# A change to a kernel

A Trainium2 kernel in Tile. Each change is traced through the code before it is run; then its result is given, and at the end why.

## The inputs

From the reference program:

~~~python
kernel_name = 'mk_perceiver_d1_seqx_r2_40a6de'
~~~

The reference program's inputs, by name, type and shape:

~~~text
x: float32 [4, 128, 512]
ctx_1024: float32 [4, 2048, 512]
L0_xattn_Wq: float32 [512, 512]
L0_xattn_bq: float32 [512]
L0_xattn_Wk: float32 [512, 512]
L0_xattn_bk: float32 [512]
L0_xattn_Wv: float32 [512, 512]
L0_xattn_bv: float32 [512]
L0_xattn_Wo: float32 [512, 512]
L0_xattn_bo: float32 [512]
L0_attn_Wq: float32 [512, 512]
L0_attn_Wk: float32 [512, 512]
L0_attn_Wv: float32 [512, 512]
L0_attn_Eq: float32 [129, 32]
L0_attn_Ek: float32 [129, 32]
L0_attn_Ev: float32 [129, 32]
L0_ffn_Wq: float32 [512, 512]
L0_ffn_bq: float32 [512]
L0_ffn_Wk: float32 [512, 512]
L0_ffn_bk: float32 [512]
L0_ffn_Wv: float32 [512, 512]
L0_ffn_bv: float32 [512]
L0_ffn_Wp: float32 [512, 512]
L0_ffn_bp: float32 [512]
L0_ffn_Wr: float32 [15, 512]
L0_ffn_br: float32 [15]
L0_ffn_Ws: float32 [2, 512]
L0_ffn_bs: float32 [2]
L0_ffn_temperature: float32 [16, 1, 1]
L0_ffn_query_embedding: float32 [16, 1, 32]
~~~

## The kernel

This version passes the check below.

~~~python
import math
from contextlib import ExitStack
import concourse.bass as bass
import concourse.tile as tile
from concourse import mybir
from concourse.masks import make_identity
from concourse._compat import with_exitstack
F32 = mybir.dt.float32
AF = mybir.ActivationFunctionType
ALU = mybir.AluOpType
AX = mybir.AxisListType
@with_exitstack
def perceiver_layer(ctx: ExitStack, tc: tile.TileContext, a: dict, out: bass.AP):
    nc = tc.nc
    P = 128
    B, T, D = a["x"].shape
    H = 16
    HD = D // H
    C = D // P
    NH = P // HD
    NK = a["ctxT"].shape[0]
    NF = H * B
    NR = a["attn_Ek"].shape[0]
    MAXD = (NR - 1) // 2
    SCALE = 1.0 / math.sqrt(HD)
    PSUM = bass.MemoryType.PSUM
    const = ctx.enter_context(tc.tile_pool(name="const", bufs=1))
    wpool = ctx.enter_context(tc.tile_pool(name="w", bufs=3))
    xpool = ctx.enter_context(tc.tile_pool(name="x", bufs=1))
    tpool = ctx.enter_context(tc.tile_pool(name="xT", bufs=1))
    tmp = ctx.enter_context(tc.tile_pool(name="tmp", bufs=2))
    small = ctx.enter_context(tc.tile_pool(name="small", bufs=2))
    dram = ctx.enter_context(tc.tile_pool(name="dram", bufs=1, space=bass.MemoryType.DRAM))
    def load_w(name, eng):
        w = wpool.tile([P, C, D], F32, tag="w", name=f"w_{name}")
        eng.dma_start(out=w, in_=a[name].rearrange("(c p) o -> p c o", p=P))
        return w
    def load_const(name, shape, src, pool=const):
        t = pool.tile(shape, F32, tag=name, name=name)
        nc.gpsimd.dma_start(out=t, in_=src)
        return t
    def load_row(name, n, pool=const):
        return load_const(f"row_{name}", [P, n], a[name].partition_broadcast(P), pool)
    s1 = ctx.enter_context(ExitStack())
    ctp = s1.enter_context(tc.tile_pool(name="s1_ct", bufs=3))
    cts = {}
    def load_ctx(n):
        cts[n] = ctp.tile([P, C, B * T], F32, tag="ct", name=f"ct{n}")
        return cts[n]
    wk = wpool.tile([P, C, D], F32, tag="w", name="w_xattn_Wk")
    load_ctx(0)
    for k in range(C):
        nc.sync.dma_start(out=cts[0][:, k, :], in_=a["ctxT"][0, :, k, :])
        nc.scalar.dma_start(out=wk[:, k, :], in_=a["xattn_Wk"][k * P : (k + 1) * P, :])
    bk = load_const("bk", [P, C], a["xattn_bk"])
    bq = load_const("bq", [P, C], a["xattn_bq"])
    x1 = xpool.tile([P, B, D], F32, tag="x", name="x1")
    for b in range(B):
        nc.sync.dma_start(out=x1[:, b, :], in_=a["x"][b])
    wq = load_w("xattn_Wq", nc.scalar)
    wv = load_w("xattn_Wv", nc.sync)
    bv_row = load_row("xattn_bv", D)
    nc.sync.dma_start(out=load_ctx(1), in_=a["ctxT"][1])
    ident = const.tile([P, P], F32, tag="ident", name="ident")
    make_identity(nc, ident)
    eps = const.tile([P, 1], F32, tag="eps", name="eps")
    nc.gpsimd.memset(eps, 1e-5)
    bo_row = load_row("xattn_bo", D)
    fbk = load_const("fbk", [P, C], a["ffn_bk"])
    temp = load_row("ffn_temperature", H)
    es, es_last = {}, {}
    for n in ("Ek", "Eq", "Ev"):
        es[n] = const.tile([NR - 1, HD], F32, tag=n, name=f"e_{n}")
        nc.gpsimd.dma_start(out=es[n], in_=a[f"attn_{n}"][0 : NR - 1, :])
        es_last[n] = const.tile([1, HD], F32, tag=f"{n}_last", name=f"e_{n}_last")
        nc.gpsimd.dma_start(out=es_last[n], in_=a[f"attn_{n}"][NR - 1 : NR, :])
    sp = const.tile([P, H], F32, tag="sp", name="sp")
    def softplus():
        spa = small.tile([P, H], F32, tag="spa", name="spa")
        nc.vector.tensor_scalar_mul(spa, temp, -1.0)
        nc.vector.tensor_tensor(spa, spa, temp, ALU.max)
        nc.scalar.activation(spa, spa, AF.Exp, scale=-1.0)
        nc.vector.tensor_scalar_add(spa, spa, 1.0)
        nc.scalar.activation(spa, spa, AF.Ln)
        nc.vector.tensor_scalar_max(sp, temp, 0.0)
        nc.vector.tensor_tensor(sp, sp, spa, ALU.add)
    NG4 = NH
    WS = 2 * T + NG4
    tabk = const.tile([P, 2 * T], F32, tag="tabk", name="tabk")
    tabq = const.tile([P, 2 * T], F32, tag="tabq", name="tabq")
    pos = const.tile([P, T], F32, tag="pos", name="pos")
    ev_dram = dram.tile([2 * T, HD], F32, tag="ev_dram", name="ev_dram")
    pos_dram = dram.tile([1, 2 * T], F32, tag="pos_dram", name="pos_dram")
    def relative_tables(rel, bank):
        sel = {}
        for rev in (True, False):
            lo, hi = T - 1 - MAXD + NG4 - 1, T - 1 + MAXD + NG4 - 1
            s = rel.tile([NR - 1, WS], F32, tag=f"sel{rev}", name=f"sel{rev}")
            e = rel.tile([1, WS], F32, tag=f"sel_last{rev}", name=f"sel_last{rev}")
            nc.gpsimd.memset(s, 0.0)
            nc.gpsimd.affine_select(
                out=s,
                in_=s,
                compare_op=ALU.not_equal,
                fill=1.0,
                base=-hi if rev else lo,
                pattern=[[1 if rev else -1, WS]],
                channel_multiplier=1,
            )
            nc.gpsimd.memset(e, 0.0)
            first, last = slice(0, lo + 1), slice(hi, WS)
            nc.gpsimd.memset(s[0:1, last if rev else first], 1.0)
            nc.gpsimd.memset(e[:, first if rev else last], 1.0)
            sel[rev] = s, e
        ones = rel.tile([HD, 1], F32, tag="ones", name="ones")
        nc.gpsimd.memset(ones, 1.0)
        flip = rel.tile([P, T], F32, tag="flip", name="flip")
        nc.gpsimd.memset(flip, 0.0)
        nc.gpsimd.affine_select(
            out=flip,
            in_=flip,
            compare_op=ALU.not_equal,
            fill=1.0,
            base=1 - T,
            pattern=[[1, T]],
            channel_multiplier=1,
        )
        yield
        def table(name, rev):
            ps = bank(f"t{name}{rev}")[0:HD, 0:WS]
            nc.tensor.matmul(ps, lhsT=es[name], rhs=sel[rev][0], start=True, stop=False)
            nc.tensor.matmul(ps, lhsT=es_last[name], rhs=sel[rev][1], start=False, stop=True)
            return ps
        for tab, name, rev in ((tabq, "Eq", False), (tabk, "Ek", True)):
            ps = table(name, rev)
            for g in range(NG4):
                at = NG4 - 1 - g
                nc.scalar.copy(tab[g * HD : (g + 1) * HD, :], ps[:, at : at + 2 * T])
        ekf = rel.tile([HD, 2 * T], F32, tag="ekf", name="ekf")
        nc.scalar.copy(ekf, table("Ek", False)[:, NG4 - 1 : NG4 - 1 + 2 * T])
        nc.gpsimd.tensor_tensor(ekf, ekf, tabq[0:HD, :], ALU.mult)
        for k in range(2):
            ps = bank(f"tev{k}")[:, 0:HD]
            cols = slice(NG4 - 1 + k * P, NG4 - 1 + (k + 1) * P)
            nc.tensor.matmul(ps, lhsT=sel[True][0][:, cols], rhs=es["Ev"], start=True, stop=False)
            nc.tensor.matmul(ps, lhsT=sel[True][1][:, cols], rhs=es_last["Ev"], start=False, stop=True)
            evs = rel.tile([P, HD], F32, tag=f"evs{k}", name=f"evs{k}")
            nc.scalar.copy(evs, ps)
            nc.sync.dma_start(out=ev_dram[k * P : (k + 1) * P, :], in_=evs)
        yield
        ps = bank("pps")
        nc.tensor.matmul(ps[0:1, 0 : 2 * T], lhsT=ones, rhs=ekf, start=True, stop=True)
        prow = rel.tile([1, 2 * T], F32, tag="prow", name="prow")
        nc.scalar.copy(prow, ps[0:1, 0 : 2 * T])
        nc.sync.dma_start(out=pos_dram, in_=prow)
        posr = rel.tile([P, T], F32, tag="posr", name="posr")
        nc.sync.dma_start(out=posr, in_=bass.AP(pos_dram.tensor, pos_dram.offset, [[1, P], [1, T]]))
        yield
        ps = bank("pflip")[:, 0:T]
        nc.tensor.matmul(ps, lhsT=posr, rhs=flip, start=True, stop=True)
        nc.scalar.copy(pos, ps)
        yield
    def layernorm_T(xt, pool, n):
        st = small.tile([P, B, 6], F32, tag="st", name=f"st{n}")
        mv = small.tile([P, B, 2], F32, tag="mv", name=f"mv{n}")
        for b in range(B):
            nc.vector.bn_stats(st[:, b, :], xt[:, b, :])
            nc.vector.bn_aggr(mv[:, b, :], st[:, b, :])
        rstd = small.tile([P, B], F32, tag="rstd", name=f"rstd{n}")
        nc.scalar.activation(rstd, mv[:, :, 1], AF.Sqrt, bias=eps)
        nc.vector.reciprocal(rstd, rstd)
        xT = tpool.tile([P, C, B * T], F32, tag="xT", name=f"xT{n}")
        for b in range(B):
            xn = tmp.tile([P, D], F32, tag="xn", name=f"xn{n}_{b}")
            nc.vector.tensor_scalar(
                xn, xt[:, b, :], mv[:, b, 0:1], rstd[:, b : b + 1], ALU.subtract, ALU.mult
            )
            transpose_to(xT[:, :, b * T : (b + 1) * T], xn, pool, f"xT{n}_{b}")
        return xT
    def transpose_to(dst, src, pool, n):
        ps = pool.tile([P, C * P], F32, tag="ps", name=f"ps_{n}")
        for c in range(C):
            nc.tensor.transpose(ps[:, c * P : (c + 1) * P], src[:, c * P : (c + 1) * P], ident)
        nc.scalar.copy(dst, ps.rearrange("p (c t) -> p c t", c=C))
    def project_T(ps, w, src, c):
        for k in range(C):
            nc.tensor.matmul(
                ps, lhsT=w[:, k, c * P : (c + 1) * P], rhs=src[:, k, :], start=(k == 0), stop=(k == C - 1)
            )
    def project(ps, w, src, b):
        for k in range(C):
            nc.tensor.matmul(
                ps, lhsT=src[:, k, b * T : (b + 1) * T], rhs=w[:, k, :], start=(k == 0), stop=(k == C - 1)
            )
    with s1:
        big = s1.enter_context(tc.tile_pool(name="s1", bufs=1))
        ktp = s1.enter_context(tc.tile_pool(name="s1_kt", bufs=4))
        vp = s1.enter_context(tc.tile_pool(name="s1_v", bufs=9))
        sc = s1.enter_context(tc.tile_pool(name="s1_sc", bufs=10))
        red = s1.enter_context(tc.tile_pool(name="s1_red", bufs=1))
        ps_g = s1.enter_context(tc.tile_pool(name="s1_ps", bufs=2, space=PSUM))
        ps_s = s1.enter_context(tc.tile_pool(name="s1_ps_s", bufs=1, space=PSUM))
        ps_o = s1.enter_context(tc.tile_pool(name="s1_ps_o", bufs=1, space=PSUM))
        ps_m = s1.enter_context(tc.tile_pool(name="s1_ps_m", bufs=1, space=PSUM))
        s1.enter_context(tc.manual_schedule())
        def bank(n):
            return ps_g.tile([P, 512], F32, tag="ps", name=f"ps_{n}")
        def banks(n):
            return ps_s.tile([P, NH, B * T], F32, tag="pss", name=f"ps4_{n}")
        HALF = NH * B * T // 2
        stat = ps_m.tile([P, 4, T], F32, tag="stat", name="stat")
        kT, v, sg, pss, mxs, sms, zs = {}, {}, {}, {}, {}, {}, {}
        def keys(n, c):
            ps = bank(f"k{n}_{c}")
            project_T(ps, wk, cts[n], c)
            keys_out(n, c, ps)
        def keys_out(n, c, ps):
            kT[n, c] = ktp.tile([P, B * T], F32, tag="kT", name=f"kT{n}_{c}")
            nc.scalar.activation(kT[n, c], ps, AF.Identity, bias=bk[:, c : c + 1])
        def values(n, b):
            v[n, b] = vp.tile([P, D], F32, tag="v", name=f"v{n}_{b}")
            ps = bank(f"v{n}_{b}")
            project(ps, wv, cts[n], b)
            nc.scalar.copy(v[n, b], ps)
            nc.gpsimd.tensor_tensor(v[n, b], v[n, b], bv_row, ALU.add)
        def scores(n, c):
            ps = banks(f"s{n}_{c}")
            for b in range(B):
                cols = slice(b * T, (b + 1) * T)
                for i in range(NH):
                    rows = slice(i * HD, (i + 1) * HD)
                    nc.tensor.matmul(
                        ps[:, i, cols], lhsT=kT[n, c][rows, cols], rhs=qT[rows, c, cols], start=True, stop=True
                    )
            pss[n, c] = ps.rearrange("p i f -> p (i f)")
            sg[n, c] = sc.tile([P, NH * B * T], F32, tag="sg", name=f"sg{n}_{c}")
            nc.scalar.copy(sg[n, c], pss[n, c])
        def largest(n, c):
            lo, hi = pss[n, c][:, 0:HALF], pss[n, c][:, HALF:]
            if c == 0:
                mxs[n] = red.tile([P, HALF], F32, tag="mx", name=f"mx{n}")
                nc.vector.tensor_tensor(mxs[n], sg[n, c][:, 0:HALF], hi, ALU.max)
            else:
                nc.vector.tensor_tensor(mxs[n], mxs[n], lo, ALU.max)
                nc.vector.tensor_tensor(mxs[n], mxs[n], hi, ALU.max)
        def fold_tail(eng, t, out, op):
            w = HALF // 2
            while w > T:
                eng.tensor_tensor(t[:, 0:w], t[:, 0:w], t[:, w : 2 * w], op)
                w //= 2
            eng.tensor_tensor(out, t[:, 0:w], t[:, w : 2 * w], op)
        def largest_tail(n):
            fold_tail(nc.vector, mxs[n], stat[:, n % 2, :], ALU.max)
        def over(n, c, row, op):
            g = sg[n, c].rearrange("p (f q) -> p f q", q=T)
            nc.vector.tensor_tensor(g, g, stat[:, row, :].unsqueeze(1).to_broadcast([P, NH * B, T]), op)
        def shifted(n, c):
            over(n, c, n % 2, ALU.subtract)
        def scaled(n, c):
            over(n, c, 2 + n % 2, ALU.mult)
        def exponentials_of(n, c):
            nc.scalar.activation(sg[n, c], sg[n, c], AF.Exp, scale=SCALE)
        def fold(eng, t, g, first):
            if first:
                eng.tensor_tensor(t, g[:, 0:HALF], g[:, HALF:], ALU.add)
            else:
                eng.tensor_tensor(t, t, g[:, 0:HALF], ALU.add)
                eng.tensor_tensor(t, t, g[:, HALF:], ALU.add)
        def total(n, c):
            if c == 0:
                sms[n] = red.tile([P, HALF], F32, tag="sm", name=f"sm{n}")
            fold(nc.gpsimd, sms[n], sg[n, c], c == 0)
        def total_tail(eng, n):
            zs[n] = small.tile([P, T], F32, tag="z", name=f"z{n}")
            fold_tail(eng, sms[n], zs[n], ALU.add)
        def inverse(n):
            nc.vector.reciprocal(stat[:, 2 + n % 2, :], zs[n])
        pso = {}
        def attend(n, c):
            pso[n, c] = ps = ps_o.tile([P, B * T], F32, tag="pso", name=f"pso{n}_{c}")
            for b in range(B):
                for i in range(NH):
                    h = c * NH + i
                    f = i * B + b
                    nc.tensor.matmul(
                        ps[i * HD : (i + 1) * HD, b * T : (b + 1) * T],
                        lhsT=v[n, b][:, h * HD : (h + 1) * HD],
                        rhs=sg[n, c][:, f * T : (f + 1) * T],
                        start=True,
                        stop=True,
                    )
        def accumulate(n, c):
            if n == 0:
                nc.vector.tensor_copy(acc[:, c, :], pso[n, c])
            else:
                nc.vector.tensor_tensor(acc[:, c, :], pso[n, c], acc[:, c, :], ALU.add)
        ps = banks("k0")
        for k in range(C):
            for c in range(C):
                nc.tensor.matmul(
                    ps[:, c, :],
                    lhsT=wk[:, k, c * P : (c + 1) * P],
                    rhs=cts[0][:, k, :],
                    start=(k == 0),
                    stop=(k == C - 1),
                )
        xT = layernorm_T(x1, ps_g, 0)
        for c in range(C):
            keys_out(0, c, ps[:, c, :])
        qT = big.tile([P, C, B * T], F32, tag="qT", name="qT")
        for c in range(C):
            ps = bank(f"q{c}")
            project_T(ps, wq, xT, c)
            nc.scalar.activation(qT[:, c, :], ps, AF.Identity, bias=bq[:, c : c + 1])
        wo = load_w("xattn_Wo", nc.scalar)
        acc = tpool.tile([P, C, B * T], F32, tag="xT", name="acc")
        for b in range(B):
            nc.gpsimd.tensor_tensor(x1[:, b, :], x1[:, b, :], bo_row, ALU.add)
        done = None
        for n in range(NK):
            if 0 < n < NK - 1:
                nc.sync.dma_start(out=load_ctx(n + 1), in_=a["ctxT"][n + 1])
            for c in range(C):
                if n:
                    keys(n, c)
                    if done:
                        attend(*done)
                    if c == 0:
                        largest_tail(n - 1)
                    shifted(n - 1, c)
                    exponentials_of(n - 1, c)
                    total(n - 1, c)
                    if c == C - 1:
                        total_tail(nc.gpsimd, n - 1)
                if n != 1:
                    values(max(n - 1, 0), c)
                scores(n, c)
                if n >= 2:
                    if c == 0:
                        inverse(n - 2)
                    scaled(n - 2, c)
                    if done:
                        accumulate(*done)
                    done = n - 2, c
                largest(n, c)
            if n == 1:
                softplus()
        m, n = NK - 2, NK - 1
        tables = relative_tables(big, bank)
        next(tables)
        attend(*done)
        accumulate(*done)
        largest_tail(n)
        for c in range(C):
            values(n, c)
            shifted(n, c)
            exponentials_of(n, c)
            if c < C // 2:
                total(n, c)
            if c == 0:
                inverse(m)
                inv = small.tile([P, T], F32, tag="inv", name="inv")
                nc.scalar.copy(inv, stat[:, 2 + m % 2, :])
        scaled(m, 0)
        attend(m, 0)
        accumulate(m, 0)
        for c in (1, 2):
            g = sg[m, c].rearrange("p (f q) -> p f q", q=T)
            nc.gpsimd.tensor_tensor(g, g, inv.unsqueeze(1).to_broadcast([P, NH * B, T]), ALU.mult)
        sm = red.tile([P, HALF], F32, tag="mx", name="sm_last")
        for c in range(C // 2, C):
            fold(nc.vector, sm, sg[n, c], c == C // 2)
        nc.vector.tensor_tensor(sms[n], sms[n], sm, ALU.add)
        total_tail(nc.vector, n)
        inverse(n)
        next(tables)
        out_ps = banks("out")
        def project_out(k):
            for b in range(B):
                nc.tensor.matmul(
                    out_ps[:, b, :],
                    lhsT=acc[:, k, b * T : (b + 1) * T],
                    rhs=wo[:, k, :],
                    start=(k == 0),
                    stop=(k == C - 1),
                )
        scaled(n, 0)
        attend(m, 1)
        accumulate(m, 1)
        attend(n, 0)
        scaled(n, 1)
        next(tables)
        accumulate(n, 0)
        scaled(n, 2)
        attend(m, 2)
        accumulate(m, 2)
        attend(n, 1)
        project_out(0)
        accumulate(n, 1)
        scaled(m, 3)
        scaled(n, 3)
        attend(n, 2)
        project_out(1)
        accumulate(n, 2)
        attend(m, 3)
        accumulate(m, 3)
        attend(n, 3)
        project_out(2)
        accumulate(n, 3)
        project_out(3)
        next(tables)
        for b in range(B):
            nc.vector.tensor_tensor(x1[:, b, :], out_ps[:, b, :], x1[:, b, :], ALU.add)
    awq = load_w("attn_Wq", nc.sync)
    awk = load_w("attn_Wk", nc.sync)
    awv = load_w("attn_Wv", nc.sync)
    with ExitStack() as s2:
        big = s2.enter_context(tc.tile_pool(name="s2", bufs=1))
        one = s2.enter_context(tc.tile_pool(name="s2_one", bufs=1))
        ps1 = s2.enter_context(tc.tile_pool(name="s2_ps", bufs=4, space=PSUM))
        ps4 = s2.enter_context(tc.tile_pool(name="s2_ps4", bufs=1, space=PSUM))
        def bank(n):
            return ps1.tile([P, 512], F32, tag="ps", name=f"s2_{n}")
        def banks(n):
            return ps4.tile([P, 4, 512], F32, tag="ps4", name=f"s2_{n}")
        NJ = T // NG4
        z = big.tile([P, NJ, NG4, NF], F32, tag="z", name="z")
        nc.gpsimd.memset(z, 0.0)
        ev_win = big.tile([P, T, HD], F32, tag="ev", name="ev_win")
        nc.sync.dma_start(
            out=ev_win.rearrange("p j d -> p (j d)"),
            in_=bass.AP(ev_dram.tensor, ev_dram.offset, [[HD, P], [1, T * HD]]),
        )
        HV = HD + 1
        v = one.tile([P, B, H, HV], F32, tag="v", name="v2")
        nc.gpsimd.memset(v[:, :, :, HD:HV], 1.0)
        def spread(src):
            for g in range(NG4):
                for i in range(NH):
                    from_ = src[i * HD : (i + 1) * HD].rearrange("p c (b j g) -> p g j c b", b=B, g=NG4)
                    to = z[g * HD : (g + 1) * HD].rearrange("p j g (c i b) -> p g i j c b", i=NH, b=B)
                    (nc.scalar.copy if i % 2 else nc.vector.tensor_copy)(to[:, g, i], from_[:, g])
        def by_position(tab, n, evacuate):
            for j in range(0, NJ, 2):
                ps = bank(f"{n}{j}")
                for k in range(2):
                    s = T - 1 - NG4 * (j + k)
                    nc.tensor.matmul(
                        ps[:, k * 256 : (k + 1) * 256],
                        lhsT=tab[:, s : s + T],
                        rhs=z[:, j + k].rearrange("p g f -> p (g f)"),
                        start=True,
                        stop=True,
                    )
                evacuate(slice(NG4 * j, NG4 * (j + 2)), ps.rearrange("p (l f) -> p f l", f=NF))
        xT = layernorm_T(x1, ps1, 1)
        qT = one.tile([P, C, B * T], F32, tag="qT", name="qT2")
        kT = one.tile([P, C, B * T], F32, tag="kT", name="kT2")
        for c in range(C):
            ps = bank(f"q{c}")
            project_T(ps, awq, xT, c)
            (nc.scalar.copy if c % 2 else nc.vector.tensor_copy)(qT[:, c, :], ps)
        spread(qT)
        for c in range(C):
            ps = bank(f"k{c}")
            project_T(ps, awk, xT, c)
            (nc.scalar.copy if c % 2 else nc.vector.tensor_copy)(kT[:, c, :], ps)
        rk = big.tile([P, NF, T], F32, tag="rk", name="rk")
        lg = big.tile([P, NF, T], F32, tag="lg", name="lg")
        def evacuate_rk(ls, ps):
            (nc.scalar.copy if ls.start % 16 else nc.vector.tensor_copy)(rk[:, :, ls], ps)
        def evacuate_lg(ms, ps):
            nc.vector.tensor_tensor(
                lg[:, :, ms], ps, pos[:, ms].unsqueeze(1).to_broadcast([P, NF, 2 * NG4]), ALU.add
            )
        by_position(tabk, "rk", evacuate_rk)
        spread(kT)
        for b in range(B):
            ps = bank(f"v{b}")
            project(ps, awv, xT, b)
            nc.scalar.copy(v[:, b, :, 0:HD], ps.rearrange("p (h d) -> p h d", d=HD))
        by_position(tabq, "lg", evacuate_lg)
        eT = big.tile([P, NF, T], F32, tag="z", name="eT2")
        nm = one.tile([P, NF], F32, tag="nm", name="nm2")
        for c in range(C):
            ps = banks(f"l{c}")
            for b in range(B):
                cols = slice(b * T, (b + 1) * T)
                for i in range(NH):
                    rows = slice(i * HD, (i + 1) * HD)
                    nc.tensor.matmul(
                        ps[:, i, cols],
                        lhsT=qT[rows, c, cols],
                        rhs=kT[rows, c, cols],
                        start=(b == 0),
                        stop=False,
                        skip_group_check=True,
                    )
            for i in range(NH):
                h = c * NH + i
                fs = slice(h * B, (h + 1) * B)
                for b in range(B):
                    nc.tensor.matmul(
                        ps[:, i, b * T : (b + 1) * T],
                        lhsT=rk[:, h * B + b, :],
                        rhs=ident,
                        start=False,
                        stop=True,
                        skip_group_check=True,
                    )
                nc.vector.tensor_tensor(
                    lg[:, fs, :], ps[:, i].rearrange("p (b m) -> p b m", b=B), lg[:, fs, :], ALU.add
                )
                nc.vector.tensor_reduce(nm[:, fs], lg[:, fs, :], axis=AX.X, op=ALU.max)
                nc.vector.tensor_scalar_mul(nm[:, fs], nm[:, fs], -SCALE)
                for f in range(fs.start, fs.stop):
                    nc.scalar.activation(
                        lg[:, f, :], lg[:, f, :], AF.Exp, bias=nm[:, f : f + 1], scale=SCALE
                    )
                pt = bank(f"t{h}")
                for b in range(B):
                    nc.tensor.transpose(pt[:, b * T : (b + 1) * T], lg[:, h * B + b, :], ident)
                (nc.scalar.copy if i % 2 else nc.vector.tensor_copy)(
                    eT[:, fs, :], pt.rearrange("p (b l) -> p b l", b=B)
                )
        oev = one.tile([P, C, B, T], F32, tag="qT", name="oev")
        NJ8 = 8
        for j0 in range(0, NJ, NJ8):
            ps = banks(f"e{j0}").rearrange("p n (k x) -> p (n k) x", k=2)
            for j in range(NJ8):
                l0 = NG4 * (j0 + j)
                nc.tensor.matmul(
                    ps[:, j],
                    lhsT=ev_win[:, T - NG4 - l0 : T - l0, :].rearrange("p g d -> p (g d)"),
                    rhs=eT[:, :, l0 : l0 + NG4].rearrange("p f g -> p g f"),
                    start=True,
                    stop=True,
                )
            for g in range(NG4):
                rows = slice((NG4 - 1 - g) * HD, (NG4 - g) * HD)
                from_ = ps[rows].rearrange("p j (g c i b) -> p g i c b j", g=NG4, i=NH, b=B)
                for i in range(NH):
                    to = oev[i * HD : (i + 1) * HD].rearrange("p c b (j g) -> p g c b j", g=NG4)
                    (nc.scalar.copy if i % 2 else nc.vector.tensor_copy)(
                        to[:, g, :, :, j0 : j0 + NJ8], from_[:, g, i]
                    )
        o = one.tile([P, B, D], F32, tag="kT", name="o2")
        rs = one.tile([P, B, H], F32, tag="rs", name="rs2")
        H2 = H // 2
        for b in range(B):
            for n in range(2):
                ps = bank(f"o{b}{n}")[:, 0 : H2 * HV].rearrange("p (h d) -> p h d", d=HV)
                for j in range(H2):
                    h = n * H2 + j
                    nc.tensor.matmul(
                        ps[:, j, :],
                        lhsT=eT[:, h * B + b, :],
                        rhs=v[:, b, h, :],
                        start=(j == 0),
                        stop=False,
                        skip_group_check=True,
                    )
                for k in range(2):
                    nc.tensor.matmul(
                        ps[:, k * NH : (k + 1) * NH, 0:HD],
                        lhsT=oev[:, 2 * n + k, b, :],
                        rhs=ident,
                        start=False,
                        stop=True,
                        skip_group_check=True,
                    )
                hs = slice(n * H2, (n + 1) * H2)
                nc.vector.reciprocal(rs[:, b, hs], ps[:, :, HD])
                nc.vector.tensor_tensor(
                    o[:, b, hs.start * HD : hs.stop * HD].rearrange("p (h d) -> p h d", d=HD),
                    ps[:, :, 0:HD],
                    rs[:, b, hs].unsqueeze(2).to_broadcast([P, H2, HD]),
                    ALU.mult,
                )
            nc.vector.tensor_tensor(x1[:, b, :], x1[:, b, :], o[:, b, :], ALU.add)
    fwq = load_w("ffn_WqT", nc.sync)
    fwk = load_w("ffn_WkT", nc.sync)
    fwv = load_w("ffn_WvT", nc.sync)
    fwp = load_w("ffn_WpT", nc.sync)
    with ExitStack() as s3:
        big = s3.enter_context(tc.tile_pool(name="s3", bufs=2))
        one = s3.enter_context(tc.tile_pool(name="s3_one", bufs=1))
        psp = s3.enter_context(tc.tile_pool(name="s3_ps", bufs=8, space=PSUM))
        def bank(n):
            return psp.tile([P, 512], F32, tag="ps", name=f"s3_{n}")
        fbq_row = load_row("ffn_bq", D, one)
        fbv_row = load_row("ffn_bv", D, one)
        fbp_row = load_row("ffn_bp", D, one)
        qe_row = load_row("ffn_query_embedding", D, one)
        brs_row = load_row("ffn_brs", H + 1, one)
        wrs = load_const("wrs", [P, C, H + 1], a["ffn_Wrs"], one)
        xT = layernorm_T(x1, psp, 2)
        for b in range(B):
            nc.gpsimd.tensor_tensor(x1[:, b, :], x1[:, b, :], fbp_row, ALU.add)
        q = one.tile([P, B, D], F32, tag="q", name="q3")
        ss = one.tile([P, B, H], F32, tag="ss", name="ss3")
        for b in range(B):
            ps = bank(f"q{b}")
            project(ps, fwq, xT, b)
            nc.vector.tensor_tensor(q[:, b, :], ps, fbq_row, ALU.add)
            sq = tmp.tile([P, D], F32, tag="xn", name=f"sq{b}")
            nc.scalar.activation(sq, q[:, b, :], AF.Square)
            nc.vector.tensor_reduce(ss[:, b, :], sq.rearrange("p (h d) -> p h d", d=HD), axis=AX.X, op=ALU.add)
        nc.scalar.activation(ss, ss, AF.Sqrt)
        nc.vector.reciprocal(ss, ss)
        qT = one.tile([P, C, B * T], F32, tag="qT", name="qT3")
        spb = sp.unsqueeze(2).to_broadcast([P, H, HD])
        for b in range(B):
            qb = q[:, b, :]
            heads = qb.rearrange("p (h d) -> p h d", d=HD)
            nc.vector.tensor_tensor(heads, heads, ss[:, b, :].unsqueeze(2).to_broadcast([P, H, HD]), ALU.mult)
            nc.vector.tensor_tensor(qb, qb, qe_row, ALU.add)
            nc.vector.tensor_tensor(heads, heads, spb, ALU.mult)
            transpose_to(qT[:, :, b * T : (b + 1) * T], qb, psp, f"qT3_{b}")
        kT = one.tile([P, C, B * T], F32, tag="kT", name="kT3")
        for c in range(C):
            ps = bank(f"k{c}")
            project_T(ps, fwk, xT, c)
            nc.scalar.activation(kT[:, c, :], ps, AF.Identity, bias=fbk[:, c : c + 1])
        v = one.tile([P, B, D], F32, tag="v", name="v3")
        for b in range(B):
            ps = bank(f"v{b}")
            project(ps, fwv, xT, b)
            nc.vector.tensor_tensor(v[:, b, :], ps, fbv_row, ALU.add)
        e = big.tile([P, NF, T], F32, tag="big", name="e3")
        eT = big.tile([P, NF, T], F32, tag="big", name="eT3")
        nm = one.tile([P, NF], F32, tag="nm", name="nm3")
        rs = one.tile([P, NF], F32, tag="rs", name="rs3")
        for h in range(H):
            c, i = divmod(h, NH)
            rows = slice(i * HD, (i + 1) * HD)
            fs = slice(h * B, (h + 1) * B)
            ps = bank(f"l{h}")
            for b in range(B):
                cols = slice(b * T, (b + 1) * T)
                nc.tensor.matmul(
                    ps[:, cols], lhsT=qT[rows, c, cols], rhs=kT[rows, c, cols], start=True, stop=True
                )
            exponentials(
                nc, e[:, fs, :], ps.rearrange("p (b k) -> p b k", b=B), nm[:, fs], rs[:, fs], SCALE
            )
        for h in range(H):
            fs = slice(h * B, (h + 1) * B)
            ps = bank(f"t{h}")
            for b in range(B):
                nc.tensor.transpose(ps[:, b * T : (b + 1) * T], e[:, h * B + b, :], ident)
            (nc.scalar.copy if h % 2 else nc.vector.tensor_copy)(
                eT[:, fs, :], ps.rearrange("p (b l) -> p b l", b=B)
            )
        nc.vector.reciprocal(rs, rs)
        o = one.tile([P, B, D], F32, tag="o", name="o3")
        oT = one.tile([P, C, B * T], F32, tag="oT", name="oT3")
        for b in range(B):
            ps = bank(f"o{b}")
            for h in range(H):
                cols = slice(h * HD, (h + 1) * HD)
                nc.tensor.matmul(ps[:, cols], lhsT=eT[:, h * B + b, :], rhs=v[:, b, cols], start=True, stop=True)
            nc.vector.tensor_tensor(
                o[:, b, :].rearrange("p (h d) -> p h d", d=HD),
                ps.rearrange("p (h d) -> p h d", d=HD),
                rs.rearrange("p (h b) -> p b h", b=B)[:, b, :].unsqueeze(2).to_broadcast([P, H, HD]),
                ALU.mult,
            )
            transpose_to(oT[:, :, b * T : (b + 1) * T], o[:, b, :], psp, f"oT3_{b}")
        NG = H - 1
        g = one.tile([P, B, H + 1], F32, tag="g", name="g")
        ps = bank("g")
        for b in range(B):
            for k in range(C):
                nc.tensor.matmul(
                    ps[:, b * (H + 1) : (b + 1) * (H + 1)],
                    lhsT=oT[:, k, b * T : (b + 1) * T],
                    rhs=wrs[:, k, :],
                    start=(k == 0),
                    stop=(k == C - 1),
                )
        nc.vector.tensor_tensor(
            g,
            ps[:, 0 : B * (H + 1)].rearrange("p (b g) -> p b g", b=B),
            brs_row.unsqueeze(1).to_broadcast([P, B, H + 1]),
            ALU.add,
        )
        gs = []
        for n, cols in (("r", slice(0, NG)), ("s", slice(NG, NG + 2))):
            part = g[:, :, cols]
            w = cols.stop - cols.start
            m = one.tile([P, B], F32, tag=f"gm{n}", name=f"gm{n}")
            z = one.tile([P, B], F32, tag=f"gz{n}", name=f"gz{n}")
            nc.vector.tensor_reduce(m, part, axis=AX.X, op=ALU.max)
            nc.vector.tensor_tensor(part, part, m.unsqueeze(2).to_broadcast([P, B, w]), ALU.subtract)
            nc.scalar.activation(part, part, AF.Exp)
            nc.vector.tensor_reduce(z, part, axis=AX.X, op=ALU.add)
            nc.vector.reciprocal(z, z)
            nc.vector.tensor_tensor(part, part, z.unsqueeze(2).to_broadcast([P, B, w]), ALU.mult)
            gs.append(part)
        top = one.tile([P, B, 8], F32, tag="top", name="top")
        for b in range(B):
            nc.vector.max(top[:, b, :], gs[0][:, b, :])
        gate = one.tile([P, B], F32, tag="gate", name="gate")
        both = one.tile([P, B], F32, tag="both", name="both")
        nc.vector.tensor_reduce(gate, top[:, :, 0:3], axis=AX.X, op=ALU.add)
        nc.vector.tensor_reduce(both, gs[1], axis=AX.X, op=ALU.add)
        nc.vector.tensor_scalar(gate, gate, 3.0, 2.0, ALU.mult, ALU.mult)
        nc.vector.tensor_tensor(gate, gate, gs[1][:, :, 1], ALU.mult)
        nc.vector.tensor_scalar_mul(both, both, 2.0)
        nc.vector.tensor_tensor(both, both, gs[1][:, :, 0], ALU.mult)
        nc.vector.tensor_tensor(gate, gate, both, ALU.add)
        for b in range(B):
            ps = bank(f"y{b}")
            project(ps, fwp, oT, b)
            y = tmp.tile([P, D], F32, tag="xn", name=f"y{b}")
            nc.vector.scalar_tensor_tensor(
                y, in0=ps, scalar=gate[:, b : b + 1], in1=x1[:, b, :], op0=ALU.mult, op1=ALU.add
            )
            nc.sync.dma_start(out=out[b], in_=y)
def exponentials(nc, e, logits, nm, rs, scale):
    nc.vector.tensor_reduce(nm, logits, axis=AX.X, op=ALU.max)
    nc.vector.tensor_scalar_mul(nm, nm, -scale)
    for b in range(e.shape[1]):
        nc.scalar.activation(
            e[:, b, :],
            logits[:, b, :],
            AF.Exp,
            bias=nm[:, b : b + 1],
            scale=scale,
            accum_out=rs[:, b : b + 1],
        )
def kernel(**inputs):
    import numpy as np
    import concourse.bacc as bacc
    from concourse.bass_utils import run_bass_kernel_spmd
    i = {n: np.asarray(v) for n, v in inputs.items()}
    P = 128
    def chunks(v):
        return np.swapaxes(v.reshape(v.shape[0] // P, P, *v.shape[1:]), 0, 1)
    ctx = i["ctx_1024"]
    nb, nk, d = ctx.shape
    sent = {
        "x": i["x"],
        "ctxT": ctx.reshape(nb, nk // P, P, d // P, P).transpose(1, 4, 3, 0, 2).reshape(nk // P, P, d // P, nb * P),
        "ffn_Wrs": chunks(np.concatenate([i["L0_ffn_Wr"], i["L0_ffn_Ws"]]).T),
        "ffn_brs": np.concatenate([i["L0_ffn_br"], i["L0_ffn_bs"]]),
        "ffn_temperature": i["L0_ffn_temperature"].reshape(-1),
        "ffn_query_embedding": i["L0_ffn_query_embedding"].reshape(-1),
    }
    for n in ("xattn_bq", "xattn_bk", "ffn_bk"):
        sent[n] = chunks(i[f"L0_{n}"])
    for n in ("Wq", "Wk", "Wv", "Wp"):
        sent[f"ffn_{n}T"] = i[f"L0_ffn_{n}"].T
    for n in (
        "xattn_Wq", "xattn_Wk", "xattn_Wv", "xattn_Wo", "xattn_bv", "xattn_bo",
        "attn_Wq", "attn_Wk", "attn_Wv", "attn_Eq", "attn_Ek", "attn_Ev",
        "ffn_bq", "ffn_bv", "ffn_bp",
    ):
        sent[n] = i[f"L0_{n}"]
    nc = bacc.Bacc("TRN2", target_bir_lowering=False, num_devices=1)
    arrays, args = {}, {}
    for n, v in sent.items():
        arrays[f"in_{n}"] = v = np.ascontiguousarray(v)
        args[n] = nc.dram_tensor(f"in_{n}", v.shape, mybir.dt.from_np(v.dtype), kind="ExternalInput").ap()
    out = nc.dram_tensor("out_0", i["x"].shape, F32, kind="ExternalOutput").ap()
    with tile.TileContext(nc) as tc:
        perceiver_layer(tc, args, out)
    r = run_bass_kernel_spmd(nc, [arrays], core_ids=[0])
    return r.results[0]["out_0"]
~~~

## The check

Each version is built for the chip and then run in the instruction-level simulator with its race detector on. The run must end, and the outputs must be finite and agree with the reference within bounds. A version can fail by a data race, a semaphore race, a deadlock, NaN or inf, wrong values, a read of memory that it has not written, or a refusal by the build. The simulator fills memory that was never written with NaN and refuses most reads of bytes that still belong to an earlier tile. Tile gives a tile its slot at its first write; tiles of one tag take their slots in the order in which the code first writes them, while other ready work may be reordered; a deadlock over slots is found when the kernel is built.

## Change 1, to the kernel above

~~~diff
--- before.py
+++ after.py
@@ -91,7 +91,7 @@
     pos = const.tile([P, T], F32, tag="pos", name="pos")
     ev_dram = dram.tile([2 * T, HD], F32, tag="ev_dram", name="ev_dram")
     pos_dram = dram.tile([1, 2 * T], F32, tag="pos_dram", name="pos_dram")
-    def relative_tables(rel, bank):
+    def relative_tables(rel, bank, last_bank):
         sel = {}
         for rev in (True, False):
             lo, hi = T - 1 - MAXD + NG4 - 1, T - 1 + MAXD + NG4 - 1
@@ -148,7 +148,7 @@
             nc.scalar.copy(evs, ps)
             nc.sync.dma_start(out=ev_dram[k * P : (k + 1) * P, :], in_=evs)
         yield
-        ps = bank("pps")
+        ps = last_bank("pps")
         nc.tensor.matmul(ps[0:1, 0 : 2 * T], lhsT=ones, rhs=ekf, start=True, stop=True)
         prow = rel.tile([1, 2 * T], F32, tag="prow", name="prow")
         nc.scalar.copy(prow, ps[0:1, 0 : 2 * T])
@@ -156,26 +156,30 @@
         posr = rel.tile([P, T], F32, tag="posr", name="posr")
         nc.sync.dma_start(out=posr, in_=bass.AP(pos_dram.tensor, pos_dram.offset, [[1, P], [1, T]]))
         yield
-        ps = bank("pflip")[:, 0:T]
+        ps = last_bank("pflip")[:, 0:T]
         nc.tensor.matmul(ps, lhsT=posr, rhs=flip, start=True, stop=True)
         nc.scalar.copy(pos, ps)
         yield
-    def layernorm_T(xt, pool, n):
+    def layernorm_T(xt, pool, n, src=None):
         st = small.tile([P, B, 6], F32, tag="st", name=f"st{n}")
         mv = small.tile([P, B, 2], F32, tag="mv", name=f"mv{n}")
-        for b in range(B):
-            nc.vector.bn_stats(st[:, b, :], xt[:, b, :])
-            nc.vector.bn_aggr(mv[:, b, :], st[:, b, :])
         rstd = small.tile([P, B], F32, tag="rstd", name=f"rstd{n}")
-        nc.scalar.activation(rstd, mv[:, :, 1], AF.Sqrt, bias=eps)
-        nc.vector.reciprocal(rstd, rstd)
         xT = tpool.tile([P, C, B * T], F32, tag="xT", name=f"xT{n}")
-        for b in range(B):
-            xn = tmp.tile([P, D], F32, tag="xn", name=f"xn{n}_{b}")
-            nc.vector.tensor_scalar(
-                xn, xt[:, b, :], mv[:, b, 0:1], rstd[:, b : b + 1], ALU.subtract, ALU.mult
-            )
-            transpose_to(xT[:, :, b * T : (b + 1) * T], xn, pool, f"xT{n}_{b}")
+        for b in range(B + 1):
+            if b < B:
+                nc.vector.bn_stats(st[:, b, :], (xt if src is None else src)[:, b, :])
+                nc.vector.bn_aggr(mv[:, b, :], st[:, b, :])
+                nc.scalar.activation(rstd[:, b : b + 1], mv[:, b, 1:2], AF.Sqrt, bias=eps)
+                if src is not None:
+                    nc.scalar.copy(xt[:, b, :], src[:, b, :])
+            if b:
+                a = b - 1
+                nc.vector.reciprocal(rstd[:, a:b], rstd[:, a:b])
+                xn = tmp.tile([P, D], F32, tag="xn", name=f"xn{n}_{a}")
+                nc.vector.tensor_scalar(
+                    xn, xt[:, a, :], mv[:, a, 0:1], rstd[:, a:b], ALU.subtract, ALU.mult
+                )
+                transpose_to(xT[:, :, a * T : b * T], xn, pool, f"xT{n}_{a}")
         return xT
     def transpose_to(dst, src, pool, n):
         ps = pool.tile([P, C * P], F32, tag="ps", name=f"ps_{n}")
@@ -234,7 +238,8 @@
                     )
             pss[n, c] = ps.rearrange("p i f -> p (i f)")
             sg[n, c] = sc.tile([P, NH * B * T], F32, tag="sg", name=f"sg{n}_{c}")
-            nc.scalar.copy(sg[n, c], pss[n, c])
+            for half in (slice(0, HALF), slice(HALF, None)):
+                nc.scalar.copy(sg[n, c][:, half], pss[n, c][:, half])
         def largest(n, c):
             lo, hi = pss[n, c][:, 0:HALF], pss[n, c][:, HALF:]
             if c == 0:
@@ -276,8 +281,10 @@
         def inverse(n):
             nc.vector.reciprocal(stat[:, 2 + n % 2, :], zs[n])
         pso = {}
-        def attend(n, c):
-            pso[n, c] = ps = ps_o.tile([P, B * T], F32, tag="pso", name=f"pso{n}_{c}")
+        def attend(n, c, ps=None, onto=False):
+            if ps is None:
+                ps = ps_o.tile([P, B * T], F32, tag="pso", name=f"pso{n}_{c}")
+            pso[n, c] = ps
             for b in range(B):
                 for i in range(NH):
                     h = c * NH + i
@@ -286,8 +293,9 @@
                         ps[i * HD : (i + 1) * HD, b * T : (b + 1) * T],
                         lhsT=v[n, b][:, h * HD : (h + 1) * HD],
                         rhs=sg[n, c][:, f * T : (f + 1) * T],
-                        start=True,
+                        start=(b == 0 and not onto),
                         stop=True,
+                        skip_group_check=True,
                     )
         def accumulate(n, c):
             if n == 0:
@@ -312,6 +320,7 @@
             ps = bank(f"q{c}")
             project_T(ps, wq, xT, c)
             nc.scalar.activation(qT[:, c, :], ps, AF.Identity, bias=bq[:, c : c + 1])
+        softplus()
         wo = load_w("xattn_Wo", nc.scalar)
         acc = tpool.tile([P, C, B * T], F32, tag="xT", name="acc")
         for b in range(B):
@@ -328,13 +337,17 @@
                     if c == 0:
                         largest_tail(n - 1)
                     shifted(n - 1, c)
-                    exponentials_of(n - 1, c)
-                    total(n - 1, c)
-                    if c == C - 1:
-                        total_tail(nc.gpsimd, n - 1)
+                    if n > 1:
+                        exponentials_of(n - 1, c)
+                        total(n - 1, c)
                 if n != 1:
                     values(max(n - 1, 0), c)
                 scores(n, c)
+                if n == 1:
+                    exponentials_of(0, c)
+                    total(0, c)
+                if n and c == C - 1:
+                    total_tail(nc.gpsimd, n - 1)
                 if n >= 2:
                     if c == 0:
                         inverse(n - 2)
@@ -343,74 +356,86 @@
                         accumulate(*done)
                     done = n - 2, c
                 largest(n, c)
-            if n == 1:
-                softplus()
         m, n = NK - 2, NK - 1
-        tables = relative_tables(big, bank)
-        next(tables)
+        def last_bank(n):
+            return ps_o.tile([P, B * T], F32, tag="pso", name=f"pso_{n}")
+        tables = relative_tables(big, bank, last_bank)
         attend(*done)
         accumulate(*done)
         largest_tail(n)
-        for c in range(C):
-            values(n, c)
-            shifted(n, c)
-            exponentials_of(n, c)
-            if c < C // 2:
-                total(n, c)
-            if c == 0:
-                inverse(m)
-                inv = small.tile([P, T], F32, tag="inv", name="inv")
-                nc.scalar.copy(inv, stat[:, 2 + m % 2, :])
-        scaled(m, 0)
-        attend(m, 0)
-        accumulate(m, 0)
-        for c in (1, 2):
-            g = sg[m, c].rearrange("p (f q) -> p f q", q=T)
-            nc.gpsimd.tensor_tensor(g, g, inv.unsqueeze(1).to_broadcast([P, NH * B, T]), ALU.mult)
-        sm = red.tile([P, HALF], F32, tag="mx", name="sm_last")
+        values(n, 0)
+        values(n, 1)
+        shifted(n, 0)
+        exponentials_of(n, 0)
+        total(n, 0)
+        inverse(m)
+        values(n, 2)
+        shifted(n, 1)
+        exponentials_of(n, 1)
+        total(n, 1)
+        values(n, 3)
+        total_tail(nc.gpsimd, n)
+        shifted(n, 2)
+        exponentials_of(n, 2)
+        shifted(n, 3)
+        exponentials_of(n, 3)
+        next(tables)
+        next(tables)
+        ps_sum = bank("sum")
         for c in range(C // 2, C):
-            fold(nc.vector, sm, sg[n, c], c == C // 2)
-        nc.vector.tensor_tensor(sms[n], sms[n], sm, ALU.add)
-        total_tail(nc.vector, n)
+            for k in range(NH):
+                nc.tensor.matmul(
+                    ps_sum,
+                    lhsT=ident,
+                    rhs=sg[n, c][:, k * B * T : (k + 1) * B * T],
+                    start=(c == C // 2 and k == 0),
+                    stop=(c == C - 1 and k == NH - 1),
+                )
+            if c == C // 2:
+                scaled(m, 0)
+                attend(m, 0)
+        scaled(m, 1)
+        attend(m, 1, bank("m1"))
+        scaled(m, 2)
+        zp = small.tile([P, T], F32, tag="z", name="zp")
+        nc.vector.tensor_reduce(zp, ps_sum.rearrange("p (b q) -> p q b", b=B), axis=AX.X, op=ALU.add)
+        nc.vector.tensor_tensor(zs[n], zs[n], zp, ALU.add)
         inverse(n)
-        next(tables)
+        attend(m, 2, bank("m2"))
         out_ps = banks("out")
+        for b in range(B):
+            nc.tensor.matmul(out_ps[:, b, :], lhsT=ident, rhs=x1[:, b, :], start=True, stop=False)
         def project_out(k):
             for b in range(B):
                 nc.tensor.matmul(
                     out_ps[:, b, :],
                     lhsT=acc[:, k, b * T : (b + 1) * T],
                     rhs=wo[:, k, :],
-                    start=(k == 0),
+                    start=False,
                     stop=(k == C - 1),
                 )
         scaled(n, 0)
-        attend(m, 1)
-        accumulate(m, 1)
-        attend(n, 0)
+        attend(n, 0, pso[m, 0], True)
         scaled(n, 1)
+        attend(n, 1, pso[m, 1], True)
+        accumulate(n, 0)
+        project_out(0)
         next(tables)
-        accumulate(n, 0)
         scaled(n, 2)
-        attend(m, 2)
-        accumulate(m, 2)
-        attend(n, 1)
-        project_out(0)
+        attend(n, 2, pso[m, 2], True)
         accumulate(n, 1)
         scaled(m, 3)
+        attend(m, 3)
+        project_out(1)
         scaled(n, 3)
-        attend(n, 2)
-        project_out(1)
+        attend(n, 3, pso[m, 3], True)
         accumulate(n, 2)
-        attend(m, 3)
-        accumulate(m, 3)
-        attend(n, 3)
+        accumulate(n, 3)
         project_out(2)
-        accumulate(n, 3)
+        next(tables)
+        nc.scalar.activation(small.tile([P, 1], F32, tag="rt", name="rt"), eps, AF.Sqrt)
         project_out(3)
-        next(tables)
-        for b in range(B):
-            nc.vector.tensor_tensor(x1[:, b, :], out_ps[:, b, :], x1[:, b, :], ALU.add)
+        xT = layernorm_T(x1, ps_g, 1, out_ps)
     awq = load_w("attn_Wq", nc.sync)
     awk = load_w("attn_Wk", nc.sync)
     awv = load_w("attn_Wv", nc.sync)
@@ -453,7 +478,6 @@
                         stop=True,
                     )
                 evacuate(slice(NG4 * j, NG4 * (j + 2)), ps.rearrange("p (l f) -> p f l", f=NF))
-        xT = layernorm_T(x1, ps1, 1)
         qT = one.tile([P, C, B * T], F32, tag="qT", name="qT2")
         kT = one.tile([P, C, B * T], F32, tag="kT", name="kT2")
         for c in range(C):
~~~

### Trace

1. Hunks, in order.
 - `relative_tables` gains `last_bank`; `pps` and `pflip` move from pool `s1_ps` (2 slots) to `s1_ps_o` (tag `pso`, 1 slot).
 - `layernorm_T` becomes a skewed loop over b = 0..B, with an optional `src` that it also copies into `xt`.
 - `scores` splits the `sg` copy into two halves.
 - `attend` takes a given tile and `onto`; `start` is now true only at b = 0 and not onto.
 - `softplus()` moves before the n loop. At n = 1, exponentials and totals move after `scores`; `total_tail` moves after `scores` for every n.
 - The tail is rewritten: `ps_sum`, `m1`, `m2`, `zp`, an identity matmul of `x1` into `out_ps`, sums of m and n held in PSUM, and `layernorm_T(x1, ps_g, 1, out_ps)` inside s1; the call in s2 goes away.

2. Shapes. `out_ps[:, b, :]` holds D columns while the tile has B*T. The 256-column steps in `by_position` equal NG4*NF. With C = NH = 4, D = 512 and HD = 32, this gives B = 4, T = 128, NF = 64 and HALF = 1024. The context has 2048 rows, so NK = 16, m = 14, n = 15. PSUM in s1 is 2 + 4 + 1 + 1 = 8 banks, unchanged by the diff.

3. Does `attend` still write the right sums? Take attend(14,0). For b = 0, i = 0..3 each matmul writes partitions 32i..32i+31, columns 0..127, with start. The Trainium skill's PSUM page says that such a start clears the bits of the bank only over the quadrants written, so i = 1 leaves quadrant 0 alone. For b = 1..3 there is no start: columns 128b.. have clear bits after the b = 0 clear in that quadrant, so they overwrite and set. At the end all 512 columns of all four quadrants are set. Then `attend(n, 0, pso[m, 0], True)` has no start anywhere and adds on every element. Each quadrant's own b = 0 start precedes its b = 1..3, since b is the outer loop. In the n loop `onto` is False, so each new tile starts with its own clear. `skip_group_check=True` covers the unusual grouping.

4. Does anything else touch those banks between m and n? pso[14,0] holds the single `pso` slot until accumulate(15,0). The third `next(tables)` (`pps`) is after `accumulate(n, 0)`, so its slot is free. attend(14,3) comes next with ps None; it needs `pps` released by the `prow` copy, already issued on ScalarE. attend(15,3) adds there, `accumulate(n, 3)` reads it, and only then does the fourth `next(tables)` write `pflip`. Four yields, four calls.

5. Slots of `s1_ps`. The second `next(tables)` takes its banks one after another, each released by a ScalarE copy. Then `sum` takes one slot and `m1` the other. `m2` needs `sum` released, which is the `zp` reduce. On VectorE that reduce follows scaled(14,0..2), which wait for nothing behind `m2`. The `ps_sum` matmuls for c = 3 precede both `m1` and `m2` on TensorE. No cycle. `m1` and `m2` are freed by accumulate(15,1) and accumulate(15,2), before the `ps_xT1_b` transposes ask for slots.

6. Is the denominator complete? total(15,0) and total(15,1) put c = 0, 1 in sms[15]; `total_tail(nc.gpsimd, n)` folds 1024 columns through w = 512 and 256 and writes 128. `ps_sum` adds eight 512-column pieces of sg[15,2] and sg[15,3] through `ident`; the first has start, the last stop. The interleaved attend(14,0) is in another bank. `zp` reduces over b in the view `p q b`, giving [128,128]. The sum has 32 + 32 = 64 terms per q, as before. Both sg tiles are read before scaled(15,2) and scaled(15,3) alter them, and after exponentials_of(15,3).

7. Tag `z` has two slots: zs[14], zs[15], then `zp`. `zp` reuses the slot of zs[14], whose last reader is `inverse(m)`, issued well before. `inverse(n)` writes row 3 of `stat`; scaled(14,3) later reads row 2. Row 3's earlier user, n = 13, finished its scaling in the n = 15 trip. All of scaled(14,0..3) and scaled(15,0..3) occur once, each before its attend. The removed GpSimd scaling of (14,1) and (14,2) is replaced by `scaled`.

8. Accumulation into `acc`: there are no `accumulate(m, c)` calls now, but pso[15,c] is the same tile as pso[14,c], so accumulate(15,c) adds both. Each `project_out(c)` follows accumulate(15,c): 0, 1, 2, 3 all hold.

9. Output group: `ident` times x1[:, b, :] starts each of four separate banks, then k = 0..3 add without start, stop at k = 3. `ident` is symmetric, so the seed is x1 itself, with `bo_row` already added by GpSimd before the loop. The `pss` slot's earlier tile s15_3 was last read by largest(15,3), issued before.

10. `layernorm_T` with src. For b, `bn_stats` reads out_ps[:, b, :] (512 columns, VectorE), then ScalarE takes the square root of one column and copies the bank into x1. These two engines read one bank, which collides if concurrent; Tile serializes same-bank pairs of two engines. At trip b+1, `tensor_scalar` uses x1 column a = b, already copied. b = 0 does statistics only; b = 4 does only a = 3. The local `a` shadows the dict, but the function never indexes the dict. The overwrite of x1 follows the identity matmul that read it, a tracked WAR.

11. Tag `xT` has one slot: xT0, `acc`, xT1. xT1's first write is the ScalarE copy after the transposes, behind `project_out(3)`, the last reader of `acc`. xT1 is in the outer pool, so it survives leaving s1, and s2 uses the Python name `xT` set there.

12. The n loop. At n = 1: shifted(0,c), scores(1,c), exponentials_of(0,c), total(0,c); after c = 3 the tail. inverse(0) at n = 2 finds zs[0] written. `sm` has one slot: total(1,0) at n = 2 comes after total_tail(0). For n > 1 the tail still follows total(n-1,3). sg: n = 2, c = 2 needs an eleventh tile; attend(0,0) was issued at c = 1, so a slot frees. v: values(15,0) is the ninth of nine, and attend(13,3) has released v[13,·] for the rest.

13. Smaller changes. `softplus` reads `temp`, loaded earlier, and writes `sp` in a const tile. The two copy halves cover 0..2047. `rt` is written and never read, harmless; `inv` is gone, so SBUF does not grow. GpSimd gets no PSUM operand: zs and sms are SBUF, and `zp` from PSUM is reduced on VectorE. VectorE has at most one PSUM tensor input in every new line.

14. Weighing. No step ended in a failure. The riskiest access is the accumulation of attend(15,c) onto pso[14,c] with starts limited to b = 0; it is closed by `start=(b == 0 and not onto)` together with the per-quadrant clear. Second is the shared reading of `out_ps` by two engines. The forecast is a pass, with some doubt left for the builder's slot handling.

Verdict before the run: it passes the check (chance of passing: 88 in 100).

### Result

The version passed the check.

## Why change 1 passed

A near version deadlocked:

~~~text
DeadlockException: Deadlock detected!
Tile w_attn_Wv_4412 (needed by I-4413, InstDMACopy from kernel.py::36) is waiting for a slot of tag 'w' of pool 'w' (bufs=3); all of that tag's slots are held by w_attn_Wk_4410, w_attn_Wq_4408, w_xattn_Wo_276.
Tile ps_pps_4240 (needed by I-4241, InstMatmult from kernel.py::152) is waiting for a slot of tag 'ps' of pool 's1_ps' (bufs=2); all of that tag's slots are held by ps_m1_4179, ps_m2_4201.
If the tiles on a line above must be live at the same time, raise bufs= for their tag or give some of them another tag.
  line 789, in kernel: with tile.TileContext(nc) as tc:
~~~

From that version to this one:

~~~diff
--- before.py
+++ after.py
@@ -92,5 +92,5 @@
     ev_dram = dram.tile([2 * T, HD], F32, tag="ev_dram", name="ev_dram")
     pos_dram = dram.tile([1, 2 * T], F32, tag="pos_dram", name="pos_dram")
-    def relative_tables(rel, bank):
+    def relative_tables(rel, bank, last_bank):
         sel = {}
         for rev in (True, False):
@@ -149,5 +149,5 @@
             nc.sync.dma_start(out=ev_dram[k * P : (k + 1) * P, :], in_=evs)
         yield
-        ps = bank("pps")
+        ps = last_bank("pps")
         nc.tensor.matmul(ps[0:1, 0 : 2 * T], lhsT=ones, rhs=ekf, start=True, stop=True)
         prow = rel.tile([1, 2 * T], F32, tag="prow", name="prow")
@@ -157,5 +157,5 @@
         nc.sync.dma_start(out=posr, in_=bass.AP(pos_dram.tensor, pos_dram.offset, [[1, P], [1, T]]))
         yield
-        ps = bank("pflip")[:, 0:T]
+        ps = last_bank("pflip")[:, 0:T]
         nc.tensor.matmul(ps, lhsT=posr, rhs=flip, start=True, stop=True)
         nc.scalar.copy(pos, ps)
@@ -358,5 +358,7 @@
                 largest(n, c)
         m, n = NK - 2, NK - 1
-        tables = relative_tables(big, bank)
+        def last_bank(n):
+            return ps_o.tile([P, B * T], F32, tag="pso", name=f"pso_{n}")
+        tables = relative_tables(big, bank, last_bank)
         attend(*done)
         accumulate(*done)
@@ -415,9 +417,9 @@
         scaled(n, 0)
         attend(n, 0, pso[m, 0], True)
-        next(tables)
         scaled(n, 1)
         attend(n, 1, pso[m, 1], True)
         accumulate(n, 0)
         project_out(0)
+        next(tables)
         scaled(n, 2)
         attend(n, 2, pso[m, 2], True)
~~~

The easiest place to break was the PSUM slot for `pps`. `s1_ps` has two slots, and `bank("m1")` and `bank("m2")` hold both until `accumulate(n, 1)` and `accumulate(n, 2)`, which come later in the code.

The near version took `pps` with `bank("pps")` right after `attend(n, 0, pso[m, 0], True)`. Its message says so: `ps_pps_4240` waits for tag `ps`, held by `ps_m1_4179` and `ps_m2_4201`. Under `manual_schedule()`, the TensorE work of `attend(n, 1, pso[m, 1], True)` likely sat behind that matmul, so neither holder was released. The `w` line is likely a consequence: `w_xattn_Wo_276` is held because the `project_out` calls never finish.

Here `ps = last_bank("pps")` draws on `ps_o`, which has one slot. That slot holds `pso[m, 0]` until `accumulate(n, 0)`, and `next(tables)` now stands after that line and before `attend(m, 3)` takes the slot again. The two edits were not run apart, so the run does not show that both were needed. At the old position the new pool would make `pps` wait for `accumulate(n, 0)`, and at the new position the old pool would make it wait for `accumulate(n, 1)`. Neither of those reads TensorE work written behind `pps`, so either edit alone may be enough.

The deciding rule comes from the code and the message: a tile needs a slot whose last user does not itself wait for work that comes behind the new tile.

On a chip. No chip run of this version is shown, and a pass in the simulator leaves that open.

The trace in hindsight. Steps 4 and 5 decided it. Step 4 places `pps` after `accumulate(n, 0)` on the single `pso` slot, and step 5 shows `m1` and `m2` filling `s1_ps` until `accumulate(15,1)` and `accumulate(15,2)`.

Step 10 is false in "b = 0 does statistics only": that trip also runs the `AF.Sqrt` activation and, with `src` given, `nc.scalar.copy(xt[:, b, :], src[:, b, :])`. The conclusion stands.

Recounts agree elsewhere: 64 terms per q, eight pieces into `ps_sum`, the eleventh `sg` tile at n = 2, c = 2, the ninth `v` tile at `values(15,0)`.

The pass settles the doubt about slots and, in the simulator, the m-plus-n sums in PSUM.

To carry over. When work that takes a PSUM tile is moved among tiles kept open for accumulation, list who holds each slot of its tag at that point, and check that no needed release waits for work that comes behind the new first write.
